# Transformer decoder layer with self-attention, cross-attention and routed expert feed-forward

A Trainium2 kernel in raw Bass, and a series of changes to it. Each change is traced through the code, then its result is given.

The kernel runs three phases over `T` tiles of 128 tokens: self-attention, cross-attention and a routed feed-forward over groups of four tiles. Each engine runs its own instruction stream; `pipeline` unrolls the first and last iterations, loops over the rest in pairs, and `stage_of` places the stages of several tiles in one iteration. The PE writes matmuls and transposes to eight PSUM banks, ACT and DVE evacuate them, Pool computes powers, masks and copies, and SP, Pool and ACT issue the DMAs. Buffers such as `xs`, `QT`, `KBD` and `VBD` have two slots chosen by the tile's parity. Order between engines, and between most dependent instructions of one engine, comes from counting semaphores, most of them in `a`, `b` and `f`.

## The inputs

The reference program's inputs, by name, type and shape:

~~~text
x: float32 [64, 64, 128]
ctx_768: float32 [64, 64, 96]
L0_attn_g1: float32 [128]
L0_attn_Wq: float32 [1024, 128]
L0_attn_Wkv: float32 [128, 128]
L0_attn_Wout: float32 [128, 1024]
L0_attn_g2: float32 [128]
L0_xattn_Wq: float32 [128, 1024]
L0_xattn_Wk: float32 [96, 1024]
L0_xattn_Wv: float32 [96, 1024]
L0_xattn_Wo: float32 [1024, 128]
L0_xattn_bo: float32 [128]
L0_ffn_Wr: float32 [8, 128]
L0_ffn_br: float32 [8]
L0_ffn_Wl1: float32 [8, 128, 512]
L0_ffn_bl1: float32 [8, 512]
L0_ffn_Wl2: float32 [8, 256, 128]
L0_ffn_bl2: float32 [8, 128]
L0_ffn_biases_N: float32 [8]
~~~

## The kernel

This version passes the check below. Parts that the changes do not touch are left out, as marked.

~~~python
from contextlib import ExitStack
import concourse.bass as bass
from concourse import mybir
F32 = mybir.dt.float32
F32R = mybir.dt.float32r
ALU = mybir.AluOpType
ACT = mybir.ActivationFunctionType
AX = mybir.AxisListType
P = 128
D = 128
SEQ = 64
PB = P // SEQ
HEADS = 16
DH = 64
NBLK = HEADS * DH // P
HBLK = NBLK // 2
EPS = 1e-5
NEG = -3.0e38
def later(t, n):
    return t >= n if isinstance(t, int) else True
def decoder(nc, x, ctxT, g1, wqT, wkvT, woutT, g2, xwq, xwk, xwv, xwo, bo, wrT, br, wl1, bl1, wl2, bl2, bN, out):
    TOK = x.shape[0]
    T = TOK // P
    CD = ctxT.shape[0]
    NE = wrT.shape[1]
    HID = wl2.shape[2] * P
    NH = HID // P
    GT = 4
    G = T // GT
    GN = GT * P
    W = NBLK * P
    HW = W // 2
    ctx = ExitStack()
    with ctx:
        def sb(name, shape, dt=F32):
            return ctx.enter_context(nc.sbuf_tensor(name, shape, dt))
        def sem(name):
            return ctx.enter_context(nc.semaphore(name))
        bank = [ctx.enter_context(nc.psum_tensor(f"bank{i}", [P, 512], F32)) for i in range(8)]
        ident = sb("ident", [P, P])
        causal = sb("causal", [P, SEQ])
        seen = sb("seen", [P, 2])
        ones = sb("ones", [P, 1])
        mhalf = sb("mhalf", [P, 32])
        euler = sb("euler", [P, 32])
# ... lines 46 to 64 left out
        X = sb("X", [P, T, D])
# ... lines 66 to 69 left out
        xn = sb("xn", [P, 2, D])
        xs = sb("xs", [P, 2, D])
        yS = sb("yS", [P, D])
        vS = sb("vS", [P, 2, DH])
# ... lines 74 to 81 left out
        QT = sb("QT", [P, 2, NBLK, P])
        KBD = sb("KBD", [P, 2, PB, NBLK, P])
        VBD = sb("VBD", [P, 2, PB, NBLK, P])
        PR = sb("PR", [P, 2, W])
        PT = sb("PT", [P, W])
        OT = sb("OT", [P, NBLK, P])
        L = sb("L", [P, HEADS])
# ... lines 89 to 101 left out
        cT_hi, cT_lo = sb("cT_hi", [CD, 2, P], F32R), sb("cT_lo", [CD, 2, P], F32R)
        xg = sb("xg", [P, GT, D])
        iota8 = sb("iota8", [P, NE])
        topi = sb("topi", [P, GT, 8], mybir.dt.uint32)
# ... lines 106 to 142 left out
        SELF_SPLITS, CROSS_SPLITS, ALL_SPLITS = 2, 4, len(slices)
# ... lines 144 to 147 left out
        b = {n: sem("b_" + n) for n in (
            "ctx", "chi", "clo", "xs", "xT_ps", "xT", "q", "qT", "k", "kbd", "v", "vbd", "s", "max", "sub", "exp",
            "zero", "sum", "rl", "pT_ps", "pT", "pv", "on", "oT_ps", "oT", "y", "r", "rb", "z1", "z2", "z3", "zrstd", "x2")}
        f = {n: sem("f_" + n) for n in (
            "xs", "xT_ps", "xT", "xhi", "xlo", "sc_ps", "sc", "scb", "top", "topi", "topf", "sel1", "sel", "smax",
            "sh", "ex", "exs", "es", "er", "ew", "ewT_ps", "ewT", "bias", "init", "w1", "silu", "g", "w2", "acc",
            "st", "mv", "ve", "rstd", "yo", "out")}
        def pipeline(eng, body, first, last):
            for i in range(first):
                body(i, i % 2)
            with eng.Fori(first // 2, T // 2 - 1) as j:
                body(2 * j, 0)
                body(2 * j + 1, 1)
            for i in range(T - 2, last + 1):
                body(i, i % 2)
        A_FIRST, B_FIRST = 6, 4
        def ffn_loop(eng, group):
            group(0, 0)
            group(1, 1)
            with eng.Fori(1, G // 2 - 1) as j:
                group(2 * j, 0)
                group(2 * j + 1, 1)
            group(G - 2, 0)
            group(G - 1, 1)
        def dve_wait(sem_, value):
            nc.vector.wait_ge(sem_, value)
            nc.vector.tensor_copy(seen[:, 1:2], seen[:, 0:1])
        def pool_copy(dst, src):
            one = ones[:, :]
            if len(src.shape) == 3:
                one = one.unsqueeze(2)
            return nc.gpsimd.tensor_tensor(dst, src, one.broadcast_to(list(src.shape)), ALU.mult)
        def stage_of(fn, i, p, back):
            t = i - back
            if isinstance(t, int) and not 0 <= t < T:
                return
            fn(t, (p - back) % 2)
        @block.sync
        def _(sp):
            x_v = x.rearrange("(t p) d -> p t d", p=P)
            sp.dma_start(X[:, 0:4, :], x_v[:, 0:4, :]).then_inc(x_first, 16)
            small = ((g1_sb[:, :], g1.rearrange("(p a) -> p a", a=1)), (wkv_sb[:, :], wkvT))
            for dst, src in small:
                sp.dma_start(dst, src).then_inc(w_self, 16)
            for n, (src, rows, _, _) in enumerate(slices):
                if n:
                    sp.wait_ge(split, 2 * n)
                sp.dma_start(stage[0:rows, :], src).then_inc(staged, 16)
                if n == 0:
                    sp.dma_start(wout_sb[:, :, :], woutT).then_inc(w_self, 16)
                    sp.dma_start(g2_sb[:, :], g2.partition_broadcast(P)).then_inc(w_self, 16)
                if n == 1:
                    sp.dma_start(X[:, 4:T, :], x_v[:, 4:T, :]).then_inc(x_rest, 16)
        @block.gpsimd
        def _(pool):
            nc.gpsimd.memset(ident[:, :], 1.0).then_inc(consts, 1)
            nc.gpsimd.memset(ones[:, :], 1.0)
            nc.gpsimd.memset(causal[:, :], 1.0).then_inc(consts, 1)
            nc.gpsimd.memset(mhalf[:, :], -0.5).then_inc(consts, 1)
            nc.gpsimd.memset(euler[:, :], 2.718281828459045).then_inc(consts, 1)
            nc.gpsimd.memset(caps[:, 0:HEADS], 16.0e12).then_inc(consts, 1)
            nc.gpsimd.memset(caps[:, HEADS:HEADS + 1], 1.0e12).then_inc(consts, 1)
            pool.wait_ge(consts, 6)
            nc.gpsimd.affine_select(out=ident[:, :], in_=ident[:, :], compare_op=ALU.is_equal, fill=0.0, base=0,
                                    pattern=[[-1, P]], channel_multiplier=1).then_inc(consts, 1)
            pool.wait_ge(consts, 7)
            nc.gpsimd.iota(iota8[:, :], pattern=[[1, NE]], base=0, channel_multiplier=0,
                           allow_small_or_imprecise_dtypes=True).then_inc(consts, 1)
            for h in range(PB):
                pool.wait_ge(consts, 8 + h)
                s = causal[h * SEQ:(h + 1) * SEQ, :]
                nc.gpsimd.affine_select(out=s, in_=s, compare_op=ALU.is_ge, fill=0.0, base=0,
                                        pattern=[[-1, SEQ]], channel_multiplier=1).then_inc(consts, 1)
            nc.gpsimd.dma_start(xwq_sb[:, :], xwq).then_inc(w_cross, 16)
            nc.gpsimd.dma_start(xwk_sb[:, :], xwk).then_inc(w_cross, 16)
            nc.gpsimd.dma_start(xwo_sb[:, :, :], xwo).then_inc(w_cross, 16)
            nc.gpsimd.dma_start(bo_sb[:, :], bo.partition_broadcast(P)).then_inc(w_cross, 16)
            nc.gpsimd.dma_start(wr_sb[:, :], wrT).then_inc(w_ffn, 16)
            nc.gpsimd.dma_start(br_sb[:, :], br.partition_broadcast(P)).then_inc(w_ffn, 16)
            nc.gpsimd.dma_start(bN_sb[:, :], bN.partition_broadcast(P)).then_inc(w_ffn, 16)
            nc.gpsimd.dma_start(wl2_sb[:, :, :, :], wl2).then_inc(w_ffn, 16)
            nc.gpsimd.dma_start(bl1_sb[:, :, :], bl1).then_inc(w_ffn, 16)
            nc.gpsimd.dma_start(bl2_sb[:, :], bl2).then_inc(w_ffn, 16)
            pool.wait_ge(consts, 10)
            def ln_in(t, p):
                pool.wait_ge(a["var"], t + 1)
                nc.gpsimd.tensor_tensor(rs[:, p, :], ve[:, p, :], mhalf[:, 0:1], ALU.pow).then_inc(a["rstd"], 1)
            def norms(t, p):
                pool.wait_ge(a["ssq"], t + 1)
                if later(t, 1):
                    pool.wait_ge(a["cap"], t)
                nc.gpsimd.tensor_tensor(rq[:, :], ssq[:, :], mhalf[:, 0:HEADS + 1], ALU.pow).then_inc(a["pow"], 1)
            def mask(t, p):
                pool.wait_ge(a["exp"], 2 * (t + 1))
                v = PR[:, p, :].rearrange("q (h k) -> q h k", k=SEQ)
                nc.gpsimd.tensor_tensor(v, v, causal[:, :].unsqueeze(1).broadcast_to([P, HEADS, SEQ]), ALU.mult)\
                  .then_inc(a["mask"], 1)
            def ln_out(t, p):
                pool.wait_ge(a["y3"], t + 1)
                nc.gpsimd.tensor_tensor(rs2[:, :], ve2[:, :], mhalf[:, 0:1], ALU.pow).then_inc(a["yrstd"], 1)
                pool.wait_ge(a["z3"], t + 1)
                nc.gpsimd.tensor_tensor(rs3[:, :], ve3[:, :], mhalf[:, 0:1], ALU.pow).then_inc(a["zrstd"], 1)
            def body(i, p):
                if isinstance(i, int) and i == 0:
                    ln_in(0, 0)
                stage_of(ln_in, i, p, -1)
                stage_of(ln_out, i, p, 4)
                stage_of(norms, i, p, 0)
                stage_of(mask, i, p, 1)
            pipeline(pool, body, A_FIRST, T + 3)
            def fetch(t, p):
                pool.wait_ge(a["x1"], t + 1)
                if later(t, 2):
                    pool.wait_ge(b["xT_ps"], t - 1)
                pool_copy(xs[:, p, :], X[:, bass.ds(t, 1), :].rearrange("q a d -> q (a d)"))\
                  .then_inc(b["xs"], 1)
            def cross_tail(t, p):
                pool.wait_ge(b["z3"], t + 1)
                nc.gpsimd.tensor_tensor(rs3[:, :], ve3[:, :], mhalf[:, 0:1], ALU.pow).then_inc(b["zrstd"], 1)
            def cross(i, p):
                if isinstance(i, int) and i == 0:
                    fetch(0, 0)
                stage_of(fetch, i, p, -1)
                stage_of(cross_tail, i, p, 3)
            pipeline(pool, cross, B_FIRST, T + 2)
            def group_front(g, p):
                pool.wait_ge(b["x2"], GT * (g + 1))
                if later(g, 1):
                    pool.wait_ge(f["xT_ps"], g)
                pool_copy(xg[:, :, :], X[:, bass.ds(g * GT, GT), :]).then_inc(f["xs"], 1)
                pool.wait_ge(f["sh"], g + 1)
                nc.gpsimd.tensor_tensor(ex[:, :, :].rearrange("p a b -> p (a b)"), euler[:, 0:GT * NE],
                                        sh[:, :, :].rearrange("p a b -> p (a b)"), ALU.pow).then_inc(f["ex"], 1)
            def group_tail(g, p):
                pool.wait_ge(f["ve"], g + 1)
                nc.gpsimd.tensor_tensor(frs[:, :], fve[:, :], mhalf[:, 0:GT], ALU.pow).then_inc(f["rstd"], 1)
            def group(g, p):
                if later(g, 1):
                    group_tail(g - 1, 1 - p)
                if not (isinstance(g, int) and g == G - 1):
                    group_front(g + 1, 1 - p)
            group_front(0, 0)
            ffn_loop(pool, group)
            group_tail(G - 1, 1)
        @block.scalar
        def _(act):
            def x_T(t, p):
                act.wait_ge(a["xT_ps"], t + 1)
                if later(t, 2):
                    act.wait_ge(a["q"], 2 * (t - 1))
                    act.wait_ge(a["xlo"], t - 1)
                nc.scalar.activation(xT[:, p, :], bank[0][:, 0:P], ACT.Copy, scale=g1_sb[:, 0:1]).then_inc(a["xT"], 1)
                act.wait_ge(a["xT"], t + 1)
                nc.scalar.activation(xT_hi[:, p, :], xT[:, p, :], ACT.Copy).then_inc(a["xhi"], 1)
            def squares(t, p):
# ... lines 303 to 326 left out
            def exp_half(t, p, c):
                if later(t, 2):
                    act.wait_ge(a["pT_ps"], 2 * (t - 1))
                act.wait_ge(a["s"], 2 * t + c + 1)
                nc.scalar.activation(PR[:, p, c * HW:(c + 1) * HW], bank[6][:, :], ACT.Exp, scale=16.0)\
                  .then_inc(a["exp"], 1)
            def p_T(t, p, c):
                if later(t, 1):
                    act.wait_ge(a["o"], 2 * t)
                v = PT[:, :].rearrange("k (s a q) -> k s a q", s=PB, a=NBLK)
                act.wait_ge(a["pT_ps"], 2 * t + c + 1)
                nc.scalar.activation(v[:, :, c * HBLK:(c + 1) * HBLK, :],
                                     bank[4 + c][:, :].rearrange("k (a s q) -> k s a q", a=HBLK, s=PB),
                                     ACT.Copy).then_inc(a["pT"], 1)
            def o_T(t, p, s):
                if later(t, 1):
                    act.wait_ge(a["y"], t)
                act.wait_ge(a["o"], 2 * t + s + 1)
                nc.scalar.activation(OT[:, :, s * SEQ:(s + 1) * SEQ],
                                     bank[7][:, :].rearrange("d (a q) -> d a q", a=NBLK), ACT.Copy)\
                  .then_inc(a["oT"], 1)
            def y_evac(t, p):
                act.wait_ge(a["y"], t + 1)
                if later(t, 1):
                    act.wait_ge(a["yn"], t)
                nc.scalar.activation(yS[:, :], bank[0][:, 0:D], ACT.Copy).then_inc(a["yS"], 1)
# ... lines 353 to 371 left out
            def bx_T(t, p):
                act.wait_ge(b["xT_ps"], t + 1)
                if later(t, 2):
                    act.wait_ge(b["q"], 2 * (t - 1))
                nc.scalar.activation(xT[:, p, :], bank[0][:, 0:P], ACT.Copy).then_inc(b["xT"], 1)
            def c_hi(t, p):
                act.wait_ge(b["ctx"], 16 * (t + 1))
                if later(t, 2):
                    act.wait_ge(b["v"], 2 * (t - 1))
                nc.scalar.activation(cT_hi[:, p, :], cT[:, p, :], ACT.Copy).then_inc(b["chi"], 1)
            def load_ctx(t, p):
                if later(t, 1):
                    act.wait_ge(b["ctx"], 16 * t)
                if later(t, 2):
                    act.wait_ge(b["k"], 2 * (t - 1))
                    act.wait_ge(b["chi"], t - 1)
                    act.wait_ge(b["clo"], t - 1)
                act.dma_start(cT[:, p, :], ctxT[:, bass.ds(t * P, P)]).then_inc(b["ctx"], 16)
            def b_q(t, p):
                if later(t, 2):
                    act.wait_ge(b["s"], 2 * (t - 1))
                for c in range(2):
                    act.wait_ge(b["q"], 2 * t + c + 1)
                    nc.scalar.activation(QT[:, p, c * HBLK:(c + 1) * HBLK, :].rearrange("d a q -> d (a q)"),
                                         bank[2 + c][:, :], ACT.Copy).then_inc(b["qT"], 1)
            def b_k(t, p, c):
                act.wait_ge(b["k"], 2 * t + c + 1)
                for h in range(2):
                    r = slice(h * DH, (h + 1) * DH)
                    k = nc.scalar.activation(KBD[r, p, :, c * HBLK:(c + 1) * HBLK, r],
                                             bank[2 + c][r, :].rearrange("d (a s k) -> d s a k", a=HBLK, s=PB),
                                             ACT.Copy)
                k.then_inc(b["kbd"], 1)
            def b_exp(t, p, c):
                act.wait_ge(b["sub"], 2 * t + c + 1)
                v = PR[:, p, c * HW:(c + 1) * HW]
                nc.scalar.activation(v, v, ACT.Exp, scale=DH ** -0.5).then_inc(b["exp"], 1)
            def b_oT(t, p):
                if later(t, 1):
                    act.wait_ge(b["y"], t)
                for c in range(2):
                    act.wait_ge(b["oT_ps"], 2 * t + c + 1)
                    nc.scalar.activation(OT[:, c * HBLK:(c + 1) * HBLK, :].rearrange("d a q -> d (a q)"),
                                         bank[4 + c][:, :], ACT.Copy).then_inc(b["oT"], 1)
            def b_pT(t, p):
                if later(t, 1):
                    act.wait_ge(b["pv"], 2 * t)
                for c in range(2):
                    act.wait_ge(b["pT_ps"], 2 * t + c + 1)
                    nc.scalar.activation(PT[:, c * HW:(c + 1) * HW], bank[4 + c][:, :], ACT.Copy)\
                      .then_inc(b["pT"], 1)
# ... lines 423 to 449 left out
            def front_ew(g, p):
                act.wait_ge(f["ewT_ps"], g + 1)
                if later(g, 1):
                    act.wait_ge(f["bias"], g)
                nc.scalar.activation(ewT[:, :], bank[6][0:NE, :], ACT.Copy).then_inc(f["ewT"], 1)
            out_v = out.rearrange("(t p) d -> p t d", p=P)
            def store(g, p):
                act.wait_ge(f["yo"], g + 1)
                if later(g, 1):
                    act.wait_ge(f["out"], 16 * g)
                act.dma_start(out_v[:, bass.ds(g * GT, GT), :], yo[:, p, :, :]).then_inc(f["out"], 16)
            def silus(g, n):
                for c in range(NH):
# ... lines 463 to 484 left out
        def _(dve):
            V = nc.vector
# ... lines 487 to 489 left out
            def split_slice(n):
                _, rows, hi, lo = slices[n]
                dve.wait_ge(staged, 16 * (n + 1))
                V.tensor_copy(hi, stage[0:rows, :]).then_inc(split, 1)
                dve.wait_ge(split, 2 * n + 1)
                V.tensor_tensor(lo, stage[0:rows, :], hi.bitcast(F32), ALU.subtract).then_inc(split, 1)
            def ln_a(t, p):
                V.bn_stats(st[:, :], X[:, bass.ds(t, 1), :].rearrange("q a d -> q (a d)")).then_inc(a["stats"], 1)
                dve_wait(a["stats"], t + 1)
                V.bn_aggr(mv[:, p, :], st[:, :]).then_inc(a["aggr"], 1)
                dve.wait_ge(a["aggr"], t + 1)
                V.tensor_scalar(ve[:, p, :], mv[:, p, 1:2], EPS, None, ALU.add).then_inc(a["var"], 1)
            def ln_b(t, p):
                dve.wait_ge(a["rstd"], t + 1)
                if later(t, 2):
                    dve.wait_ge(a["xT_ps"], t - 1)
                V.tensor_scalar(xn[:, p, :], X[:, bass.ds(t, 1), :].rearrange("q a d -> q (a d)"), mv[:, p, 0:1],
                                rs[:, p, :], ALU.subtract, ALU.mult).then_inc(a["xn"], 1)
            def x_lo(t, p):
                dve.wait_ge(a["xhi"], t + 1)
                V.tensor_tensor(xT_lo[:, p, :], xT[:, p, :], xT_hi[:, p, :].bitcast(F32), ALU.subtract)\
                  .then_inc(a["xlo"], 1)
            def sums(t, p):
                dve.wait_ge(a["sq"], 3 * (t + 1))
                if later(t, 1):
                    dve.wait_ge(a["pow"], t)
                V.tensor_reduce(ssq[:, :], wide[:, :].rearrange("q (h d) -> q h d", d=DH), AX.X, ALU.add)\
                 .then_inc(a["ssq"], 1)
# ... lines 518 to 554 left out
            def tail_a(t, p):
                dve.wait_ge(a["yS"], t + 1)
                V.bn_stats(st2[:, :], yS[:, :]).then_inc(a["y1"], 1)
                dve_wait(a["y1"], t + 1)
                V.bn_aggr(mv2[:, :], st2[:, :]).then_inc(a["y2"], 1)
                dve.wait_ge(a["y2"], t + 1)
                V.tensor_scalar(ve2[:, :], mv2[:, 1:2], EPS, None, ALU.add).then_inc(a["y3"], 1)
            def tail_b(t, p):
# ... lines 563 to 567 left out
                dve.wait_ge(a["yg"], t + 1)
                V.tensor_tensor(r1[:, :], r2[:, :], X[:, bass.ds(t, 1), :].rearrange("q a d -> q (a d)"), ALU.add)\
                 .then_inc(a["yr"], 1)
                dve.wait_ge(a["yr"], t + 1)
# ... lines 572 to 576 left out
            def tail_c(t, p):
                dve.wait_ge(a["zrstd"], t + 1)
                V.tensor_scalar(X[:, bass.ds(t, 1), :].rearrange("q a d -> q (a d)"), r1[:, :], mv3[:, 0:1],
                                rs3[:, :], ALU.subtract, ALU.mult).then_inc(a["x1"], 1)
            dve.wait_ge(x_first, 16)
# ... lines 582 to 602 left out
                if isinstance(i, int) and i < 5:
                    for n in range(SELF_SPLITS + 2 * i, SELF_SPLITS + 2 * i + 2):
                        split_slice(n)
            pipeline(dve, body, A_FIRST, T + 3)
            V.memset(KBD[:, :, :, 1:NBLK, :], 0.0)
            V.memset(VBD[:, :, :, 1:NBLK, :], 0.0).then_inc(b["zero"], 1)
            def c_lo(t, p):
                dve.wait_ge(b["chi"], t + 1)
                if later(t, 2):
                    dve.wait_ge(b["v"], 2 * (t - 1))
                V.tensor_tensor(cT_lo[:, p, :], cT[:, p, :], cT_hi[:, p, :].bitcast(F32), ALU.subtract)\
                 .then_inc(b["clo"], 1)
            def b_max(t, p, c):
                dve.wait_ge(b["s"], 2 * t + c + 1)
                v = bank[6][:, :].rearrange("q (h k) -> q h k", k=SEQ)
                V.tensor_reduce(mx[:, 0:HEADS // 2], v, AX.X, ALU.max).then_inc(b["max"], 1)
                dve.wait_ge(b["max"], 2 * t + c + 1)
                if later(t, 2):
                    dve.wait_ge(b["pT_ps"], 2 * (t - 1))
                V.tensor_tensor(PR[:, p, c * HW:(c + 1) * HW].rearrange("q (h k) -> q h k", k=SEQ), v,
                                mx[:, 0:HEADS // 2].unsqueeze(2).broadcast_to([P, HEADS // 2, SEQ]), ALU.subtract)\
                 .then_inc(b["sub"], 1)
            def b_vbd(t, p, c):
                dve.wait_ge(b["v"], 2 * t + c + 1)
                if later(t, 2):
                    dve.wait_ge(b["pv"], 2 * (t - 2) + c + 1)
                for s in range(PB):
                    for h in range(2):
                        v = V.tensor_copy(
                            VBD[h * DH:(h + 1) * DH, p, s, c * HBLK:(c + 1) * HBLK, h * DH:(h + 1) * DH],
                            bank[2 + c][s * SEQ:(s + 1) * SEQ, :].rearrange("k (a h d) -> k a h d", a=HBLK, h=2)
                            [:, :, h, :])
                v.then_inc(b["vbd"], 1)
            def b_sum(t, p):
                dve.wait_ge(b["exp"], 2 * (t + 1))
                V.tensor_reduce(L[:, :], PR[:, p, :].rearrange("q (h k) -> q h k", k=SEQ), AX.X, ALU.add)\
                 .then_inc(b["sum"], 1)
                dve.wait_ge(b["sum"], t + 1)
                V.reciprocal(rL[:, p, :], L[:, :]).then_inc(b["rl"], 1)
            def b_on(t, p, c):
                dve.wait_ge(b["pv"], 2 * t + c + 1)
                dve.wait_ge(b["rl"], t + 1)
                if later(t, 1):
                    dve.wait_ge(b["oT_ps"], 2 * t)
                hs = slice(c * HEADS // 2, (c + 1) * HEADS // 2)
                V.tensor_tensor(wide[:, c * HW:(c + 1) * HW].rearrange("q (h d) -> q h d", d=DH),
                                bank[7][:, :].rearrange("q (h d) -> q h d", d=DH),
                                rL[:, p, hs].unsqueeze(2).broadcast_to([P, HEADS // 2, DH]), ALU.mult)\
                 .then_inc(b["on"], 1)
            def b_tail_a(t, p):
                dve.wait_ge(b["y"], t + 1)
                V.tensor_tensor(r1[:, :], bank[1][:, 0:D], X[:, bass.ds(t, 1), :].rearrange("q a d -> q (a d)"),
                                ALU.add).then_inc(b["r"], 1)
                dve.wait_ge(b["r"], t + 1)
                V.tensor_tensor(r2[:, :], r1[:, :], bo_sb[:, :], ALU.add).then_inc(b["rb"], 1)
                dve.wait_ge(b["rb"], t + 1)
                V.bn_stats(st3[:, :], r2[:, :]).then_inc(b["z1"], 1)
                dve_wait(b["z1"], t + 1)
                V.bn_aggr(mv3[:, :], st3[:, :]).then_inc(b["z2"], 1)
                dve.wait_ge(b["z2"], t + 1)
                V.tensor_scalar(ve3[:, :], mv3[:, 1:2], EPS, None, ALU.add).then_inc(b["z3"], 1)
            def b_tail_b(t, p):
                dve.wait_ge(b["zrstd"], t + 1)
                V.tensor_scalar(X[:, bass.ds(t, 1), :].rearrange("q a d -> q (a d)"), r2[:, :], mv3[:, 0:1],
                                rs3[:, :], ALU.subtract, ALU.mult).then_inc(b["x2"], 1)
            dve.wait_ge(w_cross, 64)
            def cross(i, p):
                if isinstance(i, int) and i == 0:
                    c_lo(0, 0)
                stage_of(lambda t, q: b_max(t, q, 0), i, p, 1)
                stage_of(lambda t, q: b_max(t, q, 1), i, p, 1)
                stage_of(b_tail_a, i, p, 3)
                stage_of(b_sum, i, p, 1)
                stage_of(lambda t, q: b_on(t, q, 0), i, p, 2)
                stage_of(lambda t, q: b_vbd(t, q, 0), i, p, 0)
                stage_of(lambda t, q: b_on(t, q, 1), i, p, 2)
                stage_of(lambda t, q: b_vbd(t, q, 1), i, p, 0)
                stage_of(b_tail_b, i, p, 3)
                stage_of(c_lo, i, p, -1)
            pipeline(dve, cross, B_FIRST, T + 2)
            dve.wait_ge(w_ffn, 96)
            def front(g, p):
                dve.wait_ge(f["xhi"], g + 1)
                if later(g, 2):
                    dve.wait_ge(f["w1"], 2 * NH * NE * (g - 1))
                V.tensor_tensor(fT_lo[:, p, :], fT[:, p, :], fT_hi[:, p, :].bitcast(F32), ALU.subtract)\
                 .then_inc(f["xlo"], 1)
            def router(g, p):
                shape = [P, GT, NE]
                dve.wait_ge(f["sc_ps"], g + 1)
                V.tensor_tensor(sc[:, :, :], bank[7][:, 0:GT * NE].rearrange("p (a b) -> p a b", a=GT),
                                br_sb[:, :].unsqueeze(1).broadcast_to(shape), ALU.add).then_inc(f["sc"], 1)
                dve.wait_ge(f["sc"], g + 1)
                V.tensor_tensor(scb[:, :, :], sc[:, :, :], bN_sb[:, :].unsqueeze(1).broadcast_to(shape), ALU.add)\
                 .then_inc(f["scb"], 1)
                V.tensor_reduce(smax[:, :], sc[:, :, :], AX.X, ALU.max).then_inc(f["smax"], 1)
                dve.wait_ge(f["smax"], g + 1)
                V.tensor_tensor(sh[:, :, :], sc[:, :, :], smax[:, :].unsqueeze(2).broadcast_to(shape), ALU.subtract)\
                 .then_inc(f["sh"], 1)
                dve_wait(f["scb"], g + 1)
                for k in range(GT):
                    V.max(top[:, k, :], scb[:, k, :]).then_inc(f["top"], 1)
# ... lines 705 to 710 left out
                dve.wait_ge(f["topf"], g + 1)
                io = iota8[:, :].unsqueeze(1).broadcast_to(shape)
                V.tensor_tensor(sel[:, :, :], io, topf[:, :, 0:1].broadcast_to(shape), ALU.is_equal)
                V.tensor_tensor(sel1[:, :, :], io, topf[:, :, 1:2].broadcast_to(shape), ALU.is_equal)\
                 .then_inc(f["sel1"], 1)
                dve.wait_ge(f["sel1"], g + 1)
# ... lines 717 to 724 left out
                dve.wait_ge(f["er"], g + 1)
                V.tensor_tensor(ew[:, p, :, :], exs[:, :, :], er[:, :].unsqueeze(2).broadcast_to(shape), ALU.mult)\
                 .then_inc(f["ew"], 1)
            def gates(g, n):
# ... lines 729 to 749 left out
            def init(g, p):
                dve.wait_ge(f["bias"], g + 1)
                V.tensor_tensor(yacc[:, :, :], bank[7][:, :].rearrange("p (a d) -> p a d", a=GT),
                                X[:, bass.ds(g * GT, GT), :], ALU.add).then_inc(f["init"], 1)
            def out_a(g):
                dve.wait_ge(f["acc"], NE * (g + 1))
# ... lines 756 to 799 left out
        def _(pe):
            M = nc.tensor.matmul
            def three(out_, l_hi, l_lo, r_hi, r_lo):
                M(out_, l_hi, r_lo, start=True, stop=False)
                M(out_, l_lo, r_hi, start=False, stop=False)
                return M(out_, l_hi, r_hi, start=False, stop=True)
            def x_T(t, p):
                pe.wait_ge(a["xn"], t + 1)
                if later(t, 2):
                    pe.wait_ge(a["kbd"], t - 1)
                nc.tensor.transpose(bank[0][:, 0:P], xn[:, p, :], ident[:, :]).then_inc(a["xT_ps"], 1)
# ... lines 811 to 827 left out
                    pe.wait_ge(a["xT"], min(t + 2, T))
                nc.tensor.transpose(bank[0][:, 0:P], kn[:, :, :].rearrange("q s d -> q (s d)"), ident[:, :])\
                  .then_inc(a["knT"], 1)
                for c in range(2):
                    pe.wait_ge(a["qn"], 2 * t + c + 1)
                    if later(t, 2):
                        pe.wait_ge(a["pT"], 2 * (t - 2) + c + 1)
                    for k in range(HBLK):
                        blk = c * HBLK + k
                        m = nc.tensor.transpose(bank[4 + c][:, k * P:(k + 1) * P], qn[:, blk * P:(blk + 1) * P],
                                                ident[:, :])
                    m.then_inc(a["qT_ps"], 1)
            def scores(t, p, c):
                pe.wait_ge(a["kbd"], t + 1)
                pe.wait_ge(a["qT"], 2 * t + c + 1)
                if later(t, 1) or c:
                    pe.wait_ge(a["exp"], 2 * t + c)
                for k in range(HBLK):
                    for s in range(PB):
                        m = M(bank[6][s * SEQ:(s + 1) * SEQ, k * P:(k + 1) * P],
                              QT[:, p, c * HBLK + k, s * SEQ:(s + 1) * SEQ], KBD[:, p, s, 0, :],
                              start=True, stop=True)
                m.then_inc(a["s"], 1)
            def p_T(t, p, c):
                pe.wait_ge(a["norm"], t + 1)
                if isinstance(t, int) and t + 1 >= T:
                    pe.wait_ge(a["qT"], 2 * T)
                else:
                    pe.wait_ge(a["qT"], 2 * (t + 1) + c + 1)
                for k in range(HBLK):
                    blk = c * HBLK + k
                    m = nc.tensor.transpose(bank[4 + c][:, k * P:(k + 1) * P], PR[:, p, blk * P:(blk + 1) * P],
                                            ident[:, :])
                m.then_inc(a["pT_ps"], 1)
            def values(t, p, s):
                pe.wait_ge(a["pT"], 2 * (t + 1))
                pe.wait_ge(a["v"], t + 1)
                if later(t, 1) or s:
                    pe.wait_ge(a["oT"], 2 * t + s)
                M(bank[7][:, :], VBD[:, p, s, 0, :], PT[:, s * HW:(s + 1) * HW], start=True, stop=True)\
                    .then_inc(a["o"], 1)
            def project(t, p):
                pe.wait_ge(a["oT"], 2 * (t + 1))
                if isinstance(t, int) and t + 4 >= T:
                    pe.wait_ge(a["xT"], T)
                    pe.wait_ge(a["kbd"], min(t + 3, T))
                else:
                    pe.wait_ge(a["xT"], t + 5)
                for k in range(NBLK):
                    m = M(bank[0][:, 0:D], OT[:, k, :], wout_sb[:, k, :], start=(k == 0), stop=(k == NBLK - 1))
                m.then_inc(a["y"], 1)
# ... lines 879 to 900 left out
            def bx_T(t, p):
                pe.wait_ge(b["xs"], t + 1)
                if later(t, 1):
                    pe.wait_ge(b["xT"], t)
                nc.tensor.transpose(bank[0][:, 0:P], xs[:, p, :], ident[:, :]).then_inc(b["xT_ps"], 1)
            def b_q(t, p, c):
                pe.wait_ge(b["xT"], t + 1)
# ... lines 908 to 914 left out
            def b_k(t, p, c):
                pe.wait_ge(b["ctx"], 16 * (t + 1))
                pe.wait_ge(b["qT"], 2 * t + c + 1)
                for k in range(HBLK):
                    blk = c * HBLK + k
                    m = M(bank[2 + c][:, k * P:(k + 1) * P], xwk_sb[:, blk * P:(blk + 1) * P], cT[:, p, :],
                          start=True, stop=True)
                m.then_inc(b["k"], 1)
            def b_v(t, p, c):
                pe.wait_ge(b["clo"], t + 1)
                pe.wait_ge(b["kbd"], 2 * t + c + 1)
                s = slice(c * HW, (c + 1) * HW)
                three(bank[2 + c][:, :], cT_hi[:, p, :], cT_lo[:, p, :], xwv_hi[:, s], xwv_lo[:, s])\
                    .then_inc(b["v"], 1)
# ... lines 929 to 958 left out
            def b_y(t, p):
                pe.wait_ge(b["oT"], 2 * (t + 1))
                if later(t, 1):
                    pe.wait_ge(b["r"], t)
                for k in range(NBLK):
                    m = M(bank[1][:, 0:D], OT[:, k, :], xwo_sb[:, k, :], start=(k == 0), stop=(k == NBLK - 1))
                m.then_inc(b["y"], 1)
            def b_pv(t, p, c):
                pe.wait_ge(b["pT"], 2 * t + c + 1)
                pe.wait_ge(b["vbd"], 2 * t + c + 1)
                if later(t, 1) or c:
                    pe.wait_ge(b["on"], 2 * t + c)
                for k in range(HBLK):
                    for s in range(PB):
                        blk = c * HBLK + k
                        m = M(bank[7][s * SEQ:(s + 1) * SEQ, k * P:(k + 1) * P],
                              PT[:, blk * P + s * SEQ:blk * P + (s + 1) * SEQ], VBD[:, p, s, blk, :],
                              start=True, stop=True)
                m.then_inc(b["pv"], 1)
            def cross(i, p):
                if isinstance(i, int) and i == 0:
                    bx_T(0, 0)
                stage_of(lambda t, q: b_q(t, q, 0), i, p, 0)
                stage_of(lambda t, q: b_s(t, q, 0), i, p, 1)
                stage_of(lambda t, q: b_q(t, q, 1), i, p, 0)
                stage_of(lambda t, q: b_k(t, q, 0), i, p, 0)
                stage_of(b_oT, i, p, 3)
                stage_of(lambda t, q: b_s(t, q, 1), i, p, 1)
                stage_of(lambda t, q: b_k(t, q, 1), i, p, 0)
                stage_of(b_pT, i, p, 2)
                stage_of(b_y, i, p, 3)
                stage_of(lambda t, q: b_pv(t, q, 0), i, p, 2)
                stage_of(lambda t, q: b_v(t, q, 0), i, p, 0)
                stage_of(lambda t, q: b_pv(t, q, 1), i, p, 2)
                stage_of(lambda t, q: b_v(t, q, 1), i, p, 0)
                stage_of(bx_T, i, p, -1)
            pipeline(pe, cross, B_FIRST, T + 2)
            pe.wait_ge(b["x2"], T)
            pe.wait_ge(w_ffn, 96)
            pe.wait_ge(split, 2 * ALL_SPLITS)
            def front_x(g, p):
                pe.wait_ge(f["xs"], g + 1)
                if later(g, 1):
                    pe.wait_ge(f["ewT"], g)
                for tt in range(GT):
                    m = nc.tensor.transpose(bank[6][:, tt * P:(tt + 1) * P], xg[:, tt, :], ident[:, :])
                m.then_inc(f["xT_ps"], 1)
            def front_scores(g, p):
                pe.wait_ge(f["xT"], g + 1)
                if later(g, 1):
                    pe.wait_ge(f["init"], g)
                for tt in range(GT):
                    m = M(bank[7][:, tt * NE:(tt + 1) * NE], fT[:, p, tt * P:(tt + 1) * P], wr_sb[:, :],
                          start=True, stop=True)
                m.then_inc(f["sc_ps"], 1)
            def front_ew(g, p):
                pe.wait_ge(f["ew"], g + 1)
                for tt in range(GT):
                    m = nc.tensor.transpose(bank[6][0:NE, tt * P:(tt + 1) * P], ew[:, p, tt, :], ident[:, :])
                m.then_inc(f["ewT_ps"], 1)
            def front_bias(g, p):
                pe.wait_ge(f["ewT"], g + 1)
                for tt in range(GT):
                    m = M(bank[7][:, tt * D:(tt + 1) * D], ewT[:, tt * P:(tt + 1) * P], bl2_sb[:, :],
                          start=True, stop=True)
                m.then_inc(f["bias"], 1)
# ... lines 1025 to 1033 left out
            def layer2(g, n):
                k = NE * g + n
                pe.wait_ge(f["g"], NH * (k + 1))
                if later(k, 2):
                    pe.wait_ge(f["acc"], k - 1)
                for tt in range(GT):
                    for c in range(NH):
                        m = M(bank[4 + n % 2][:, tt * D:(tt + 1) * D], gT[:, n % 2, c, tt * P:(tt + 1) * P],
                              wl2_sb[:, n, c, :], start=(c == 0), stop=(c == NH - 1))
                m.then_inc(f["w2"], 1)
            def group(g, p):
                more = not (isinstance(g, int) and g == G - 1)
                for n in range(NE):
                    if n == 0:
                        pe.wait_ge(f["xlo"], g + 1)
                    layer1(g, n, p)
                    if n:
                        layer2(g, n - 1)
                    elif later(g, 1):
                        layer2(g - 1, NE - 1)
                    if more:
                        if n == 1:
                            front_x(g + 1, 1 - p)
                        if n == 3:
                            front_scores(g + 1, 1 - p)
                        if n == 6:
                            front_ew(g + 1, 1 - p)
                        if n == 7:
                            front_bias(g + 1, 1 - p)
            front_x(0, 0)
            front_scores(0, 0)
            front_ew(0, 0)
            front_bias(0, 0)
            ffn_loop(pe, group)
            layer2(G - 1, NE - 1)
def kernel(x, ctx_768, L0_attn_g1, L0_attn_Wq, L0_attn_Wkv, L0_attn_Wout, L0_attn_g2, L0_xattn_Wq, L0_xattn_Wk,
           L0_xattn_Wv, L0_xattn_Wo, L0_xattn_bo, L0_ffn_Wr, L0_ffn_br, L0_ffn_Wl1, L0_ffn_bl1, L0_ffn_Wl2, L0_ffn_bl2,
           L0_ffn_biases_N):
    import numpy as np
    import concourse.bacc as bacc
    from concourse.bass_utils import run_bass_kernel_spmd
    def lay(v, shape=None, order=None):
        v = np.asarray(v)
        if shape is not None:
            v = v.reshape(shape)
        if order is not None:
            v = v.transpose(order)
        return np.ascontiguousarray(v)
    B, S, width = x.shape
    NE, _, H2 = L0_ffn_Wl1.shape
    arrays = {
        "x": lay(x, (B * S, width)),
        "ctxT": lay(ctx_768, (B * S, -1), (1, 0)),
        "g1": lay(L0_attn_g1),
        "wqT": lay(L0_attn_Wq, None, (1, 0)),
        "wkvT": lay(L0_attn_Wkv, None, (1, 0)),
        "woutT": lay(L0_attn_Wout, (width, NBLK, P), (2, 1, 0)),
        "g2": lay(L0_attn_g2),
        "xwq": lay(L0_xattn_Wq),
        "xwk": lay(L0_xattn_Wk),
        "xwv": lay(L0_xattn_Wv),
        "xwo": lay(L0_xattn_Wo, (NBLK, P, width), (1, 0, 2)),
        "bo": lay(L0_xattn_bo),
        "wrT": lay(L0_ffn_Wr, None, (1, 0)),
        "br": lay(L0_ffn_br),
        "wl1": lay(L0_ffn_Wl1, None, (1, 0, 2)),
        "bl1": lay(L0_ffn_bl1, (NE, H2 // P, P), (2, 0, 1)),
        "wl2": lay(L0_ffn_Wl2, (NE, H2 // 2 // P, P, width), (2, 0, 1, 3)),
        "bl2": lay(L0_ffn_bl2),
        "bN": lay(L0_ffn_biases_N),
    }
    nc = bacc.Bacc("TRN2", target_bir_lowering=False, num_devices=1)
    args = [nc.dram_tensor(f"in_{n}", v.shape, F32, kind="ExternalInput").ap() for n, v in arrays.items()]
    out = nc.dram_tensor("out", (B * S, width), F32, kind="ExternalOutput").ap()
    decoder(nc, *args, out)
    r = run_bass_kernel_spmd(nc, [{f"in_{n}": v for n, v in arrays.items()}], core_ids=[0])
    return r.results[0]["out"].reshape(B, S, width)
~~~

## The check

Each version is built for the chip and then run in the instruction-level simulator with its race detector on. The run must end, and the outputs must be finite and agree with the reference within bounds. A version can fail by a data race (a PSUM bank conflict among them), a semaphore race, a deadlock, NaN or inf, wrong values, a read of memory that it has not written, or a refusal by the build. The simulator fills memory that was never written with NaN and refuses most reads of bytes that still belong to an earlier tile.

## Change 1, to the kernel above

This one passes the check and is taken as given; a later change starts from it.

~~~diff
--- before.py
+++ after.py
@@ -259,7 +259,7 @@
                 pool.wait_ge(a["x1"], t + 1)
                 if later(t, 2):
                     pool.wait_ge(b["xT_ps"], t - 1)
-                pool_copy(xs[:, p, :], X[:, bass.ds(t, 1), :].rearrange("q a d -> q (a d)"))\
+                nc.gpsimd.tensor_copy(xs[:, p, :], X[:, bass.ds(t, 1), :].rearrange("q a d -> q (a d)"))\
                   .then_inc(b["xs"], 1)
             def cross_tail(t, p):
                 pool.wait_ge(b["z3"], t + 1)
@@ -274,7 +274,7 @@
                 pool.wait_ge(b["x2"], GT * (g + 1))
                 if later(g, 1):
                     pool.wait_ge(f["xT_ps"], g)
-                pool_copy(xg[:, :, :], X[:, bass.ds(g * GT, GT), :]).then_inc(f["xs"], 1)
+                nc.gpsimd.tensor_copy(xg[:, :, :], X[:, bass.ds(g * GT, GT), :]).then_inc(f["xs"], 1)
                 pool.wait_ge(f["sh"], g + 1)
                 nc.gpsimd.tensor_tensor(ex[:, :, :].rearrange("p a b -> p (a b)"), euler[:, 0:GT * NE],
                                         sh[:, :, :].rearrange("p a b -> p (a b)"), ALU.pow).then_inc(f["ex"], 1)
@@ -850,6 +850,8 @@
                 m.then_inc(a["s"], 1)
             def p_T(t, p, c):
                 pe.wait_ge(a["norm"], t + 1)
+                if later(t, T - 1):
+                    pass
                 if isinstance(t, int) and t + 1 >= T:
                     pe.wait_ge(a["qT"], 2 * T)
                 else:
@@ -1066,11 +1068,17 @@
             front_bias(0, 0)
             ffn_loop(pe, group)
             layer2(G - 1, NE - 1)
+def build(shapes, out_shape):
+    import concourse.bacc as bacc
+    nc = bacc.Bacc("TRN2", target_bir_lowering=False, num_devices=1)
+    args = [nc.dram_tensor(f"in_{n}", s, F32, kind="ExternalInput").ap() for n, s in shapes.items()]
+    out = nc.dram_tensor("out", out_shape, F32, kind="ExternalOutput").ap()
+    decoder(nc, *args, out)
+    return nc
 def kernel(x, ctx_768, L0_attn_g1, L0_attn_Wq, L0_attn_Wkv, L0_attn_Wout, L0_attn_g2, L0_xattn_Wq, L0_xattn_Wk,
            L0_xattn_Wv, L0_xattn_Wo, L0_xattn_bo, L0_ffn_Wr, L0_ffn_br, L0_ffn_Wl1, L0_ffn_bl1, L0_ffn_Wl2, L0_ffn_bl2,
            L0_ffn_biases_N):
     import numpy as np
-    import concourse.bacc as bacc
     from concourse.bass_utils import run_bass_kernel_spmd
     def lay(v, shape=None, order=None):
         v = np.asarray(v)
@@ -1102,9 +1110,6 @@
         "bl2": lay(L0_ffn_bl2),
         "bN": lay(L0_ffn_biases_N),
     }
-    nc = bacc.Bacc("TRN2", target_bir_lowering=False, num_devices=1)
-    args = [nc.dram_tensor(f"in_{n}", v.shape, F32, kind="ExternalInput").ap() for n, v in arrays.items()]
-    out = nc.dram_tensor("out", (B * S, width), F32, kind="ExternalOutput").ap()
-    decoder(nc, *args, out)
+    nc = build({n: v.shape for n, v in arrays.items()}, (B * S, width))
     r = run_bass_kernel_spmd(nc, [{f"in_{n}": v for n, v in arrays.items()}], core_ids=[0])
     return r.results[0]["out"].reshape(B, S, width)
~~~

## Change 2, to the kernel above

~~~diff
--- before.py
+++ after.py
@@ -625,7 +625,7 @@
             def b_vbd(t, p, c):
                 dve.wait_ge(b["v"], 2 * t + c + 1)
                 if later(t, 2):
-                    dve.wait_ge(b["pv"], 2 * (t - 2) + c + 1)
+                    dve.wait_ge(b["pv"], 2 * (t - 1))
                 for s in range(PB):
                     for h in range(2):
                         v = V.tensor_copy(
~~~

The change makes `b_vbd` wait, from the third tile on, for `b["pv"]` to reach `2 * (t - 1)` for either value of `c`. Two things are to be checked: whether `b_pv` can reach that count without needing a DVE step that comes after the waiting `b_vbd`, and whether the count covers every read of the `VBD` half about to be overwritten.

For tile `t` the DVE's `cross` issues `b_on` of tile `t - 2` with `c` 0, `b_vbd` with `c` 0, `b_on` with `c` 1, then `b_vbd` with `c` 1. The count `2 * (t - 1)` is completed by `b_pv` of tile `t - 2` with `c` 1. That step waits for `b["on"]` at `2 * (t - 2) + 1`, given by the `b_on` ahead of the waiting `b_vbd`, and for `b["vbd"]` at `2 * (t - 2) + 2`, given two iterations before. The second `b_on`, directly behind the first `b_vbd`, already needed the same `b["pv"]` count. Only four copies for tile `t` move behind that wait, and the `b_pv` that reads them comes two iterations on. The count is reachable.

The slot was last read by `b_pv` of tile `t - 2`, which ends its halves at counts `2t - 3` and `2t - 2`. The new value, `2t - 2`, covers both. The increment sits on the last of eight matmuls, and the Trainium skill's TensorE page states that matmuls complete in program order. Every read of either half is finished before the overwrite.

Verdict: it passes the check.

Result: the version passed the check.

## Change 3, on top of change 2

~~~diff
--- before.py
+++ after.py
@@ -671,6 +671,7 @@
                     c_lo(0, 0)
                 stage_of(lambda t, q: b_max(t, q, 0), i, p, 1)
                 stage_of(lambda t, q: b_max(t, q, 1), i, p, 1)
+                stage_of(lambda t, q: b_vbd(t, q, 0), i, p, 0)
                 stage_of(b_tail_a, i, p, 3)
                 stage_of(b_sum, i, p, 1)
                 stage_of(lambda t, q: b_on(t, q, 0), i, p, 2)
~~~

The change adds a call of `b_vbd` with `c` equal to 0 after the two `b_max` calls in the DVE's `cross`, and keeps the existing calls. Two things are to be checked: whether each count of `b["vbd"]` in `b_pv` stands for the half it is about to read, and whether the `b["pv"]` count awaited by the added call can be reached before the `b_on` calls that follow it.

`b_vbd` now adds 3 to `b["vbd"]` per tile, in the order `c` 0, `c` 0, `c` 1. `b_pv` of tile 0 with `c` 1 waits for 2, which the two `c` 0 calls make. The count no longer stands for the half read.

In iteration 2 the added call waits for `b["pv"]` at 2. `b_pv` of tile 0 with `c` 1 gives it after `b["on"]` reaches 1, from a `b_on` behind the added call. That circle would stop tile 2, on a chip as well, but iteration 0 comes first.

There the DVE issues `c_lo` of tile 0, then `b_vbd` of tile 0 with `c` 0 twice; the stages between them are out of range. The first copy of each call writes `VBD[0:64, 0, 0, 0:4, 0:64]`. The second call's only wait is `b["v"]` at 1, already met. Through `b_v`'s wait on `b["clo"]` it orders the DVE behind `c_lo` and what precedes that, not behind the first call. The Trainium skill's VectorE page says the flush after an operation is not a data-visibility fence. Two writes of the same bytes of `VBD` stand unsynchronised.

Verdict: it fails with a data race.

Result: the version failed with a data race.

~~~text
RaceCondition: Single-core race (core 0)
WRITE(VBD) without proper synchronization with prior op WRITE(VBD) which is DVE instruction #991, but this WRITE is only synchronized with DVE instructions through #990.
Prior Instruction I-2487 : DVE TensorCopy wait:S[b_v]>=1 out=[dt.float32@VBD_set:[[4096, 64], [128, 4], [1, 64]]] in=[dt.float32@bank2_set:[[512, 64], [128, 4], [1, 64]]] 
Current Instruction I-2492 : DVE TensorCopy wait:S[b_v]>=1 out=[dt.float32@VBD_set:[[4096, 64], [128, 4], [1, 64]]] in=[dt.float32@bank2_set:[[512, 64], [128, 4], [1, 64]]] 
~~~

## Change 4, on top of change 1

This one passes the check and is taken as given; later changes start from it.

~~~diff
--- before.py
+++ after.py
@@ -259,7 +259,7 @@
                 pool.wait_ge(a["x1"], t + 1)
                 if later(t, 2):
                     pool.wait_ge(b["xT_ps"], t - 1)
-                nc.gpsimd.tensor_copy(xs[:, p, :], X[:, bass.ds(t, 1), :].rearrange("q a d -> q (a d)"))\
+                pool_copy(xs[:, p, :], X[:, bass.ds(t, 1), :].rearrange("q a d -> q (a d)"))\
                   .then_inc(b["xs"], 1)
             def cross_tail(t, p):
                 pool.wait_ge(b["z3"], t + 1)
@@ -274,7 +274,7 @@
                 pool.wait_ge(b["x2"], GT * (g + 1))
                 if later(g, 1):
                     pool.wait_ge(f["xT_ps"], g)
-                nc.gpsimd.tensor_copy(xg[:, :, :], X[:, bass.ds(g * GT, GT), :]).then_inc(f["xs"], 1)
+                pool_copy(xg[:, :, :], X[:, bass.ds(g * GT, GT), :]).then_inc(f["xs"], 1)
                 pool.wait_ge(f["sh"], g + 1)
                 nc.gpsimd.tensor_tensor(ex[:, :, :].rearrange("p a b -> p (a b)"), euler[:, 0:GT * NE],
                                         sh[:, :, :].rearrange("p a b -> p (a b)"), ALU.pow).then_inc(f["ex"], 1)
~~~

## Change 5, on top of change 4

~~~diff
--- before.py
+++ after.py
@@ -625,7 +625,7 @@
             def b_vbd(t, p, c):
                 dve.wait_ge(b["v"], 2 * t + c + 1)
                 if later(t, 2):
-                    dve.wait_ge(b["pv"], 2 * (t - 2) + c + 1)
+                    dve.wait_ge(b["pv"], 2 * (t - 1))
                 for s in range(PB):
                     for h in range(2):
                         v = V.tensor_copy(
@@ -671,12 +671,12 @@
                     c_lo(0, 0)
                 stage_of(lambda t, q: b_max(t, q, 0), i, p, 1)
                 stage_of(lambda t, q: b_max(t, q, 1), i, p, 1)
+                stage_of(lambda t, q: b_vbd(t, q, 0), i, p, 0)
                 stage_of(b_tail_a, i, p, 3)
                 stage_of(b_sum, i, p, 1)
                 stage_of(lambda t, q: b_on(t, q, 0), i, p, 2)
-                stage_of(lambda t, q: b_vbd(t, q, 0), i, p, 0)
+                stage_of(lambda t, q: b_vbd(t, q, 1), i, p, 0)
                 stage_of(lambda t, q: b_on(t, q, 1), i, p, 2)
-                stage_of(lambda t, q: b_vbd(t, q, 1), i, p, 0)
                 stage_of(b_tail_b, i, p, 3)
                 stage_of(c_lo, i, p, -1)
             pipeline(dve, cross, B_FIRST, T + 2)
@@ -989,10 +989,10 @@
                 stage_of(lambda t, q: b_k(t, q, 1), i, p, 0)
                 stage_of(b_pT, i, p, 2)
                 stage_of(b_y, i, p, 3)
+                stage_of(lambda t, q: b_v(t, q, 0), i, p, 0)
                 stage_of(lambda t, q: b_pv(t, q, 0), i, p, 2)
-                stage_of(lambda t, q: b_v(t, q, 0), i, p, 0)
+                stage_of(lambda t, q: b_v(t, q, 1), i, p, 0)
                 stage_of(lambda t, q: b_pv(t, q, 1), i, p, 2)
-                stage_of(lambda t, q: b_v(t, q, 1), i, p, 0)
                 stage_of(bx_T, i, p, -1)
             pipeline(pe, cross, B_FIRST, T + 2)
             pe.wait_ge(b["x2"], T)
~~~

The change makes `b_vbd` wait for `b["pv"]` at `2 * (t - 1)`, moves both `b_vbd` calls earlier in the DVE's `cross`, and puts each `b_v` before its `b_pv` on the PE. Two things are to be checked: whether `bank[2 + c]` is free when `b_v` writes it, and whether `b_pv` can reach the awaited count before the `b_on` calls that follow `b_vbd`.

`b_v` writes `bank[2 + c]` after waiting for `b["kbd"]` at `2 * t + c + 1`. ACT's `b_k` adds that increment on the second of its two reads of the same bank. `b_pv` writes `bank[7]`, so putting `b_v` ahead of it brings no new user to `bank[2 + c]`. The keys in that bank have been read out when `b_v` writes.

In iteration 2 the DVE's order is two `b_max` calls of tile 1, `b_vbd` of tile 2 with `c` 0, `b_sum` of tile 1, then `b_on` of tile 0 with `c` 0. That `b_vbd` waits for `b["pv"]` at `2 * (2 - 1)`, which is 2. On the PE, `b_pv` of tile 0 with `c` 0 has no wait on `b["on"]` and brings `b["pv"]` to 1. The second increment is due from `b_pv` of tile 0 with `c` 1, which waits for `b["on"]` at 1.

`b["on"]` is 0, and its first increment comes from the `b_on` behind the waiting `b_vbd`. The DVE waits for `b["pv"]` to go from 1 to 2, and the PE waits for `b["on"]` to go from 0 to 1. Neither queue can move.

Verdict: it deadlocks.

Result: the version deadlocked.

~~~text
DeadlockException: Deadlock detected!
simulate(): machine quiescent with 44 timeline(s) still parked — deadlock:
  core 0 I-2533: parked on SemWait { wait: SyncWait { sync_type: semaphore, id: 177, ant_name: Some("b_pv"), wait_mode: sem_ge_imm, wait_value: Some(2), wait_reg: None }, receive_overhead_ns: 7 }
  core 0 I-2534: parked on DeviceAcquire { device: Engine { engine: DVE, component: WAIT_STAGE }, role: OTHER, parts: DeviceParts { mask: 65535, mode: 0 } }
  core 0 I-2535: parked on DeviceAcquire { device: Engine { engine: DVE, component: WAIT_STAGE }, role: OTHER, parts: DeviceParts { mask: 65535, mode: 0 } }
  core 0 I-2536: parked on DeviceAcquire { device: Engine { engine: DVE, component: WAIT_STAGE }, role: OTHER, parts: DeviceParts { mask: 65535, mode: 0 } }
[cut]
~~~
